# Rework of the seam between the norm and GRU passes: row normalisation, attention staging, early loads and tensor-engine filler matmuls

A Trainium2 kernel in raw Bass, reviewed for correctness before it was run.

## The reference

~~~python
import numpy as np
import jax
import jax.numpy as jnp
def _softmax(x, axis=-1):
    return jax.nn.softmax(x, axis=axis)
def _gelu(x):
    return jax.nn.gelu(x, approximate=True)
def _silu(x):
    return jax.nn.silu(x)
def _sigmoid(x):
    return jax.nn.sigmoid(x)
def _layernorm(x, axis=-1, eps=1e-05):
    m = jnp.mean(x, axis=axis, keepdims=True)
    v = jnp.var(x, axis=axis, keepdims=True)
    return (x - m) / jnp.sqrt(v + eps)
def _scatter_add(tgt, idx, src, axis=0):
    return tgt.at[idx].add(src)
def _segment_sum(src, seg, n):
    return jax.ops.segment_sum(src, seg, n)
kernel_name = 'mk_gnn_resnorm_d2_gnn_r64_b99cff'
def setup_inputs(seed: int=0):
    np.random.seed(seed)
    _w = jnp.asarray
    def _rec_inputs():
        import jax
        import jax.numpy as jnp
        _gk = jax.random.key(seed)
        x = -0.000202 + 1 * jax.random.normal(jax.random.fold_in(_gk, 1), (50000, 128), jnp.float32)
        src = jax.random.randint(jax.random.fold_in(_gk, 2), (25000,), 0, 50000, jnp.int32)
        dst = jax.random.randint(jax.random.fold_in(_gk, 3), (25000,), 0, 50000, jnp.int32)
        _o = jnp.argsort(dst, stable=True)
        src = src[_o]
        dst = dst[_o]
        return (x, src, dst)
    x, src, dst = _rec_inputs()
    def _L0_gnn_setup():
        import jax, jax.numpy as jnp
        import numpy as np
        from jax.ops import segment_sum
        N_NODES = 50000
        N_EDGES = 12500
        IN_DIM, HID_DIM, OUT_DIM = (128, 256, 128)
        def _glorot(key, shape):
            lim = np.sqrt(6.0 / (shape[0] + shape[1]))
            return jax.random.uniform(key, shape, jnp.float32, -lim, lim)
        def gcn_conv(x, W, b, src, dst, n_nodes):
            h = x @ W
            deg = segment_sum(jnp.ones_like(src, dtype=h.dtype), dst, num_segments=n_nodes) + 1.0
            dinv = jax.lax.rsqrt(deg)
            norm = dinv[src] * dinv[dst]
            msg = h[src] * norm[:, None]
            agg = segment_sum(msg, dst, num_segments=n_nodes)
            agg = agg + h * (dinv * dinv)[:, None]
            return agg + b
        key = jax.random.key(seed)
        ks = jax.random.split(key, 4)
        x = jax.random.normal(ks[0], (N_NODES, IN_DIM), jnp.float32)
        edge_index = jax.random.randint(ks[1], (2, N_EDGES), 0, N_NODES, jnp.int64)
        W1 = _glorot(ks[2], (IN_DIM, HID_DIM))
        b1 = jnp.zeros((HID_DIM,), jnp.float32)
        W2 = _glorot(ks[3], (HID_DIM, OUT_DIM))
        b2 = jnp.zeros((OUT_DIM,), jnp.float32)
        return {'x': x, 'edge_index': edge_index, 'W1': W1, 'b1': b1, 'W2': W2, 'b2': b2}
    _L0_gnn_all = _L0_gnn_setup()
    _L0_gnn_in = {k: v for k, v in _L0_gnn_all.items() if k in ('W1', 'b1', 'W2', 'b2')}
    del _L0_gnn_all
    def _L1_gnn_setup():
        import jax, jax.numpy as jnp
        import numpy as np
        N_NODES = 50000
        N_EDGES = 12500
        DIM = 128
        BN_EPS = 1e-05
        key = jax.random.key(seed)
        ks = jax.random.split(key, 12)
        d = DIM
        s = 1.0 / np.sqrt(d)
        x = jax.random.normal(ks[0], (N_NODES, d), dtype=jnp.float32)
        edge_index = jax.random.randint(ks[1], (2, N_EDGES), 0, N_NODES, dtype=jnp.int64)
        W_msg = jax.random.uniform(ks[2], (d, d), jnp.float32, -s, s)
        b_msg = jax.random.uniform(ks[3], (d,), jnp.float32, -s, s)
        sa = 1.0 / np.sqrt(2 * d)
        W_att = jax.random.uniform(ks[4], (2 * d, 1), jnp.float32, -sa, sa)
        b_att = jax.random.uniform(ks[5], (1,), jnp.float32, -sa, sa)
        W_ih = jax.random.uniform(ks[6], (3 * d, d), jnp.float32, -s, s)
        b_ih = jax.random.uniform(ks[7], (3 * d,), jnp.float32, -s, s)
        W_hh = jax.random.uniform(ks[8], (3 * d, d), jnp.float32, -s, s)
        b_hh = jax.random.uniform(ks[9], (3 * d,), jnp.float32, -s, s)
        gamma = jnp.ones((d,), jnp.float32)
        beta = jnp.zeros((d,), jnp.float32)
        return {'x': x, 'edge_index': edge_index, 'W_msg': W_msg, 'b_msg': b_msg, 'W_att': W_att, 'b_att': b_att, 'W_ih': W_ih, 'b_ih': b_ih, 'W_hh': W_hh, 'b_hh': b_hh, 'gamma': gamma, 'beta': beta}
    _L1_gnn_all = _L1_gnn_setup()
    _L1_gnn_in = {k: v for k, v in _L1_gnn_all.items() if k in ('W_msg', 'b_msg', 'W_att', 'b_att', 'W_ih', 'b_ih', 'W_hh', 'b_hh', 'gamma', 'beta')}
    del _L1_gnn_all
    return {'x': x, 'src': src, 'dst': dst, 'L0_gnn_W1': _L0_gnn_in['W1'], 'L0_gnn_b1': _L0_gnn_in['b1'], 'L0_gnn_W2': _L0_gnn_in['W2'], 'L0_gnn_b2': _L0_gnn_in['b2'], 'L1_gnn_W_msg': _L1_gnn_in['W_msg'], 'L1_gnn_b_msg': _L1_gnn_in['b_msg'], 'L1_gnn_W_att': _L1_gnn_in['W_att'], 'L1_gnn_b_att': _L1_gnn_in['b_att'], 'L1_gnn_W_ih': _L1_gnn_in['W_ih'], 'L1_gnn_b_ih': _L1_gnn_in['b_ih'], 'L1_gnn_W_hh': _L1_gnn_in['W_hh'], 'L1_gnn_b_hh': _L1_gnn_in['b_hh'], 'L1_gnn_gamma': _L1_gnn_in['gamma'], 'L1_gnn_beta': _L1_gnn_in['beta']}
def reference(x, src, dst, L0_gnn_W1, L0_gnn_b1, L0_gnn_W2, L0_gnn_b2, L1_gnn_W_msg, L1_gnn_b_msg, L1_gnn_W_att, L1_gnn_b_att, L1_gnn_W_ih, L1_gnn_b_ih, L1_gnn_W_hh, L1_gnn_b_hh, L1_gnn_gamma, L1_gnn_beta):
    import jax
    import jax.numpy as jnp
    def _L0_gnn_ref(x, edge_index, W1, b1, W2, b2):
        import jax, jax.numpy as jnp
        import numpy as np
        from jax.ops import segment_sum
        N_NODES = 50000
        N_EDGES = 12500
        IN_DIM, HID_DIM, OUT_DIM = (128, 256, 128)
        def _glorot(key, shape):
            lim = np.sqrt(6.0 / (shape[0] + shape[1]))
            return jax.random.uniform(key, shape, jnp.float32, -lim, lim)
        def gcn_conv(x, W, b, src, dst, n_nodes):
            h = x @ W
            deg = segment_sum(jnp.ones_like(src, dtype=h.dtype), dst, num_segments=n_nodes) + 1.0
            dinv = jax.lax.rsqrt(deg)
            norm = dinv[src] * dinv[dst]
            msg = h[src] * norm[:, None]
            agg = segment_sum(msg, dst, num_segments=n_nodes)
            agg = agg + h * (dinv * dinv)[:, None]
            return agg + b
        src, dst = (edge_index[0], edge_index[1])
        h = gcn_conv(x, W1, b1, src, dst, N_NODES)
        h = jax.nn.relu(h)
        out = gcn_conv(h, W2, b2, src, dst, N_NODES)
        return out
    def _L1_gnn_ref(x, edge_index, W_msg, b_msg, W_att, b_att, W_ih, b_ih, W_hh, b_hh, gamma, beta):
        import jax, jax.numpy as jnp
        import numpy as np
        N_NODES = 50000
        N_EDGES = 12500
        DIM = 128
        BN_EPS = 1e-05
        num_nodes, d = x.shape
        src = edge_index[0]
        dst = edge_index[1]
        xs = x[src]
        xd = x[dst]
        att = jax.nn.sigmoid(xs @ W_att[:d] + xd @ W_att[d:] + b_att)
        messages = (xs @ W_msg + b_msg) * att
        aggregated = jax.ops.segment_sum(messages, dst, num_segments=num_nodes)
        gi = aggregated @ W_ih.T + b_ih
        gh = x @ W_hh.T + b_hh
        i_r, i_z, i_n = jnp.split(gi, 3, axis=1)
        h_r, h_z, h_n = jnp.split(gh, 3, axis=1)
        r = jax.nn.sigmoid(i_r + h_r)
        z = jax.nn.sigmoid(i_z + h_z)
        n = jnp.tanh(i_n + r * h_n)
        h_new = (1.0 - z) * n + z * x
        mean = jnp.mean(h_new, axis=0)
        var = jnp.var(h_new, axis=0)
        return gamma * (h_new - mean) * jax.lax.rsqrt(var + BN_EPS) + beta
    edge_index = jnp.stack([src, dst])
    x = _layernorm(x + _L0_gnn_ref(x, edge_index, L0_gnn_W1, L0_gnn_b1, L0_gnn_W2, L0_gnn_b2), axis=-1)
    x = _layernorm(x + _L1_gnn_ref(x, edge_index, L1_gnn_W_msg, L1_gnn_b_msg, L1_gnn_W_att, L1_gnn_b_att, L1_gnn_W_ih, L1_gnn_b_ih, L1_gnn_W_hh, L1_gnn_b_hh, L1_gnn_gamma, L1_gnn_beta), axis=-1)
    return x
_drawn_inputs = setup_inputs
def setup_inputs(seed=0):
    import zlib
    import numpy as np
    out = dict(_drawn_inputs(seed))
    spreads = {'L0_gnn_b1': (0.0, 0.1),
     'L0_gnn_b2': (0.0, 0.1),
     'L1_gnn_gamma': (1.0, 0.2),
     'L1_gnn_beta': (0.0, 0.1)}
    factors = {'L1_gnn_b_msg': 8.0, 'L1_gnn_W_att': 3.107, 'L1_gnn_b_ih': 5.182, 'L1_gnn_b_hh': 6.134}
    for name, (base, spread) in spreads.items():
        noise = np.random.default_rng([zlib.crc32(name.encode()), seed]).standard_normal(out[name].shape)
        drawn = base * np.exp(spread * noise) if base else spread * noise
        out[name] = jnp.asarray(drawn.astype(out[name].dtype))
    for name, factor in factors.items():
        out[name] = (out[name] * factor).astype(out[name].dtype)
    return out
~~~

## The kernel before

This version passed the check below.

Parts that the change does not touch are left out, as marked.

~~~python
from contextlib import ExitStack
import concourse.bass as bass
import numpy as np
from concourse import mybir
N = 50000
E = 25000
D = 128
P = 128
J = 4
GN = J * P
NG = -(-N // GN)
NP = NG * GN
NT = NG * J
TAIL = N - (NG - 1) * GN
U = 4
KEPT = 54
FREE = NG - KEPT
PAIRS = 5
STEPPED = 2
OH_SLOTS = 2
ET = -(-E // P)
BATCHES = ET // (2 * PAIRS)
REST = ET // 2 - BATCHES * PAIRS
EP = ET * P
EL = EP + P
DM = D + 2
FAST_COLS = ((0, 172), (172, 170), (342, 170))
W = len(FAST_COLS)
WT = W * NG
WIDE = 2 * P
BACK = max(at - P * w for w, (at, n) in enumerate(FAST_COLS))
LATE = NG - 4
AD_CHUNKS = [min(P, NT - at) for at in range(0, NT, P)]
NOWHERE = 1000.0
PAD_DST = 65535
SKIP = 1 << 20
SURE = 1e30
LN_EPS = 1e-5
BN_EPS = 1e-5
ALU = mybir.AluOpType
ACT = mybir.ActivationFunctionType
AX_X = mybir.AxisListType.X
F32 = mybir.dt.float32
I32 = mybir.dt.int32
F16 = mybir.dt.float16
# ... lines 46 to 54 left out
SLOW = Mode([(P * j, P) for j in range(J)], P, [0] * J, [[(j, 0)] for j in range(J)], 1)
FAST = Mode(FAST_COLS, WIDE, [at - P * w for w, (at, n) in enumerate(FAST_COLS)],
            [[(w, P * (j - w)) for w in (j - 1, j) if 0 <= w < W] for j in range(J)], W)
class Group:
    def __init__(self, i, c, kept=None, unroll=U):
        self.i, self.c, self.unroll = i, c, unroll
        self.index = i * unroll + c
# ... lines 62 to 88 left out
def wait_all_dmas(eng, slots, n=1, groups=NG):
    for u, sem in enumerate(slots):
        eng.wait_ge(sem, 16 * n * len(range(u, groups, len(slots))))
def wait(eng, sem, value):
    if isinstance(value, int) and value <= 0:
        return
    eng.wait_ge(sem, value)
def in_register(eng, value):
    return value if isinstance(value, int) else eng.to_reg(value)
def run_pass(eng, step, lag, kept_only=False, unroll=U):
    def at(i, u, kept=None):
        def group_of(stage_lag):
            g = Group(i, u - stage_lag, kept, unroll)
# ... lines 102 to 115 left out
    for t in range(last * unroll, NG + lag):
        step(at(t // unroll, t % unroll))
def run_turns(eng, step, lag):
    def at(i, u):
        def turn_of(stage_lag):
# ... lines 121 to 131 left out
def build_gnn(nc, x, xT, src, dst, w1, b1, w2, b2, wmsg, bmsg, watt, batt, wih, bih, whh, bhh, gamma, beta, out):
    ctx = ExitStack()
    with ctx:
        def sb(name, shape, dt=F32):
            return ctx.enter_context(nc.sbuf_tensor(name, shape, dt))
        def sem(name):
            return ctx.enter_context(nc.semaphore(name))
        def sems(name, k):
            return [sem(f"{name}{u}") for u in range(k)]
        XP = nc.dram_tensor("XP", [NG, P, J * D], F32).ap()
        G2 = nc.dram_tensor("G2", [NG, P, J * D], F32).ap()
        MT = nc.dram_tensor("MT", [NG, P, J * DM], F32).ap()
        SUM = nc.dram_tensor("SUM", [NG, P, J * D], F32).ap()
        SUMM = nc.dram_tensor("SUMM", [NG, P, J * DM], F32).ap()
        OWN = nc.dram_tensor("OWN", [NG, P, J * D], F32).ap()
        YT = nc.dram_tensor("YT", [NG, P, GN], F32).ap()
        HT = nc.dram_tensor("HT", [FREE, P, GN], F32).ap()
        HN = nc.dram_tensor("HN", [FREE, P, GN], F32).ap()
        AD = nc.dram_tensor("AD", [NG, J, P], F32).ap()
        DQ = nc.dram_tensor("DQ", [NG, J, P], F32).ap()
# ... lines 152 to 162 left out
        bank = [ctx.enter_context(nc.psum_tensor(f"bank{b}", [P, 512], F32)) for b in range(8)]
# ... lines 164 to 182 left out
        ROWI = sb("ROWI", [P, WT], I32)
        LOC = sb("LOC", [P, J * NG])
        WD = sb("WD", [P, J * NG])
        DINV = sb("DINV", [P, NT])
        DSQ = sb("DSQ", [P, NT])
# ... lines 188 to 240 left out
        def early(name, shape, dt=F32):
            return first_steps.enter_context(nc.sbuf_tensor(name, shape, dt))
# ... lines 243 to 289 left out
        AD_ALL = DSQ
# ... lines 291 to 334 left out
        W_LOADS = 15
        CONSTS = 15
        ROUND = 16 * FREE // 4
# ... lines 338 to 397 left out
        def general_vector(dve, n, width, link):
            flag = dve.value_load(slow_i[0:1, 0:1], min_val=0, max_val=1)
            q = gen
            with dve.If(flag > 0):
                with dve.Fori(0, ET) as t:
# ... lines 403 to 417 left out
                    if n == 2:
                        dve.wait_ge(q["attd"], t * 16 + 16)
                        nc.vector.tensor_tensor(e_att[:, 0:1], e_msg[:, D:D + 1], e_tgt[:, D + 1:DM], ALU.add).then_inc(q["msg"], 1)
                        dve.wait_ge(q["msg"], t + 1)
                        dve.wait_ge(q["att"], t + 1)
                        nc.vector.tensor_scalar(e_msg[:, 0:width], e_msg[:, 0:width], e_att[:, 1:2], None, ALU.mult).then_inc(q["same"], 1)
                    else:
                        dve.wait_ge(q["place"], t * 3 + (3 * n * ET + 3))
                        nc.vector.tensor_copy(one_f[:, 1:2], one_f[:, 0:1]).then_inc(q["same"], 1)
                    dve.wait_ge(q["prod"], t + (n * ET + 1))
                    nc.vector.tensor_tensor(e_new[:, 0:width], e_sum[:, 0:width], bank[6][:, 0:width], ALU.add).then_inc(q["total"], 1)
                    dve.wait_ge(q["total"], t + (n * ET + 1))
                    if n == 2:
# ... lines 431 to 435 left out
        def _(sp):
# ... lines 437 to 449 left out
            with sp.Fori(0, KEPT) as i:
                sp.dma_start(keep[:, bass.ds(i * GN, GN)], x[bass.ds(i + FREE, 1)].rearrange("a p n -> (a p) n")).then_inc(kept_in, 16)
            def scale(group_of):
                if (g := group_of(0)) and not g.kept:
# ... lines 454 to 456 left out
                if g := group_of(3):
                    done, half = in_register(sp, g.done()), in_register(sp, g.done() - FREE)
                    wait(sp, s_done, done)
                    if g.kept:
                        wait(sp, s_half, half)
                    sp.dma_start(group_of_table(XP, g), scaled_in(g)).then_inc(scaled_st(g), 16)
            run_pass(sp, scale, 3, unroll=8)
            sp.wait_ge(ready, 1)
            general_clear(sp, 0, SUM, D, lambda: wait_scaled_stored(sp))
            sp.wait_ge(dq_st, 16 * len(AD_CHUNKS))
            def conv(group_of):
                if g := group_of(0):
                    k = g.slot(2)
# ... lines 470 to 472 left out
                if (g := group_of(0)) and not g.kept:
                    k = g.slot(4)
                    wait(sp, a_xbs, g.index if g.fixed and g.index < 4 else g.freed(4))
                    sp.dma_start(a_x[k], group_of_table(x, g)).then_inc(x_in[k], 16)
                if g := group_of(6):
# ... lines 478 to 486 left out
            general_clear(sp, 1, SUM, D, conv_stored)
            def norm(group_of):
                if g := group_of(0):
                    k = g.slot(4)
                    wait(sp, n_zz, g.freed(4))
                    if g.fixed and g.index < 4:
                        wait(sp, n_agg, g.index)
                    sp.dma_start(n_r[k], group_of_table(OWN, g)).then_inc(n_in[k], 16)
                if g := group_of(6):
                    k = g.slot(4)
                    wait(sp, n_trc, g.done())
                    sp.dma_start(group_of_table(YT, g), n_T[k]).then_inc(n_yst[k], 16)
                if g := group_of(8):
                    k = g.slot(8)
                    wait(sp, n_mc, g.done())
                    sp.dma_start(group_of_table(MT, g), n_m[k][:]).then_inc(n_mst[k], 16)
                    if not g.kept:
                        wait(sp, n_hk, g.done())
                        sp.dma_start(group_of_table(HN, g), n_h[g.slot(4)]).then_inc(h_st[g.slot(4)], 16)
            run_pass(sp, norm, 8, unroll=8)
            sp.wait_ge(n_ad, 1)
            for q, rows in enumerate(AD_CHUNKS):
                sp.dma_start(ad_rows[q * P:q * P + rows, :], n_r[0][0:rows, q * P:(q + 1) * P]).then_inc(ad_st, 16)
            def stored():
                wait_all_dmas(sp, n_yst)
                wait_all_dmas(sp, n_mst)
                sp.wait_ge(ad_st, 16 * len(AD_CHUNKS))
                wait_all_dmas(sp, h_st, 1, FREE)
            general_clear(sp, 2, SUMM, DM, stored)
            for k in range(2):
                sp.dma_start(c_y[k], YT[k:k + 1].rearrange("a p n -> (a p) n")).then_inc(c_iny[k], 16)
            def gru(group_of):
                if g := group_of(0):
                    k = g.slot(4)
                    wait(sp, c_sgs, g.index if g.fixed and g.index < 4 else g.freed(4))
                    sp.dma_start(c_ad[k], row_of_group(AD, g))\
                      .then_inc(c_ina[k], 16)
                if g := group_of(2):
                    k = g.slot(4)
                    wait(sp, c_ds, g.freed(4))
                    wait(sp, c_pz, g.freed(4))
                    if not (g.fixed and g.index < 2):
                        sp.dma_start(c_y[k], group_of_table(YT, g)).then_inc(c_iny[k], 16)
                    if not g.kept:
                        wait(sp, c_t1, g.freed(4))
                        sp.dma_start(c_hn[k], group_of_table(HN, g)).then_inc(h_in[k], 16)
                if (g := group_of(7)) and not g.kept:
                    k = g.slot(4)
                    wait(sp, c_hh, g.done())
                    sp.dma_start(group_of_table(HT, g), c_h[k]).then_inc(h_st[k], 16)
            run_pass(sp, gru, 7)
            wait_all_dmas(sp, h_st, 2, FREE)
            sp.wait_ge(c_sqs, FREE)
            def final(turn_of):
                if g := turn_of(0):
# ... lines 542 to 545 left out
                    if not g.kept:
                        sp.dma_start(o_h[k // 2], group_of_table(HT, g)).then_inc(h_in[k // 2], 16)
                    sp.dma_start(o_y[k], group_of_table(YT, g)).then_inc(o_iny[k], 16)
                if g := turn_of(14):
                    k = g.slot(8)
# ... lines 551 to 556 left out
        def _(pool):
            exact = dict(allow_small_or_imprecise_dtypes=True)
            nc.gpsimd.iota(col_h[:], [[1, NT], [0, 2]], base=0, channel_multiplier=0, **exact).then_inc(consts, 1)
            nc.gpsimd.iota(col_s[:], [[1, NT + 1]], base=-1, channel_multiplier=0, **exact).then_inc(consts, 1)
            nc.gpsimd.iota(bound_c[:, 0:1], [[0, 1]], base=FAST_COLS[0][0], channel_multiplier=GN, **exact).then_inc(consts, 1)
            nc.gpsimd.iota(bound_c[:, 1:2], [[0, 1]], base=FAST_COLS[1][0], channel_multiplier=GN, **exact).then_inc(consts, 1)
            nc.gpsimd.iota(bound_c[:, 2:3], [[0, 1]], base=FAST_COLS[2][0], channel_multiplier=GN, **exact).then_inc(consts, 1)
            nc.gpsimd.iota(bound_r[:, 0, :], [[GN, NG]], base=FAST_COLS[0][0], channel_multiplier=0, **exact).then_inc(consts, 1)
            nc.gpsimd.iota(bound_r[:, 1, :], [[GN, NG]], base=FAST_COLS[1][0], channel_multiplier=0, **exact).then_inc(consts, 1)
            nc.gpsimd.iota(bound_r[:, 2, :], [[GN, NG]], base=FAST_COLS[2][0], channel_multiplier=0, **exact).then_inc(consts, 1)
            nc.gpsimd.memset(ones[:], 1.0).then_inc(consts, 1)
            nc.gpsimd.iota(iota_b[:], [[1, BACK + WIDE]], base=-BACK, channel_multiplier=0, **exact).then_inc(consts, 1)
# ... lines 569 to 583 left out
            for arr, win in ((src, win_src), (dst, win_dst)):
                flat = arr.rearrange("(a b) -> a b", b=1)
                for w in range(W):
                    nc.gpsimd.indirect_dma_start(win[0:NG, w, :], None, flat,
                                                 bass.IndirectOffsetOnAxis(ap=start_i[0:NG, w:w + 1], axis=0)).then_inc(windows, 16)
            def gathers(n, rows, sums, sums_by_row, width, used_rows, stored):
                flag = pool.value_load(slow_i[0:1, 0:1], min_val=0, max_val=1)
                with pool.If(flag < 1):
# ... lines 592 to 600 left out
                    for u in range(4):
                        pool.wait_ge(landed[u], 16 * FAST.landings * (n + 1) * groups_of_slot(u, 4))
                with pool.If(flag > 0):
                    stored()
                general_pool(pool, n, rows, sums_by_row, width)
                with pool.If(flag > 0):
                    for index in range(NG):
# ... lines 608 to 610 left out
                        nc.gpsimd.dma_start(gath[k][:, :, 0:width],
                                            sums[index].rearrange("p (j d) -> p j d", d=width)).then_inc(landed[k], 16)
                    for u in range(4):
                        pool.wait_ge(landed[u], 16 * SLOW.landings * (n + 1) * groups_of_slot(u, 4))
# ... lines 615 to 619 left out
            def norm_rows_stored():
                wait_all_dmas(pool, n_yst)
                wait_all_dmas(pool, n_mst)
                pool.wait_ge(n_agg, NG)
            pool.wait_ge(ready, 1)
            pool.wait_ge(dinv_ready, 4)
            for part, rows in enumerate(AD_CHUNKS):
                nc.gpsimd.dma_start(dq_rows[part * P:part * P + rows, :], spare[3][0:rows, part * P:(part + 1) * P]).then_inc(dq_st, 16)
            pool.wait_ge(dq_st, 16 * len(AD_CHUNKS))
            gathers(0, xp_rows, SUM, sum_rows, D, a_agg, scaled_rows_stored)
            gathers(1, g2_rows, SUM, sum_rows, D, n_agg, conv_rows_stored)
# ... lines 631 to 641 left out
        def _(act):
# ... lines 643 to 654 left out
            act.wait_ge(dinv_ready, 1)
            act.wait_ge(kept_in, 16 * KEPT)
            def scale(group_of):
                if g := group_of(0):
# ... lines 659 to 663 left out
                    elif g.fixed and g.index == FREE:
                        wait(act, s_done, FREE)
                    wait(act, scaled_st(g), scaled_freed(g))
                    for j in range(3 if g.kept else 0, J):
# ... lines 668 to 672 left out
            wait_scaled_stored(act)
            def conv(group_of):
                if g := group_of(3):
                    k = g.slot(2)
# ... lines 677 to 686 left out
                        own = slice(j * D, (j + 1) * D)
                        last = nc.scalar.activation(a_g[k][:, own], bank[6 + g.slot(2)][:, own], ACT.Copy,
                                                    scale=DINV[:, bass.ds(g.index * J + j, 1)])
                    last.then_inc(a_gs, 1)
            run_pass(act, conv, 4)
            wait_all_dmas(act, a_st)
            wait_all_dmas(act, own_st)
            def norm(group_of):
                if g := group_of(2):
                    k = g.slot(4)
                    wait(act, n_var, g.done())
                    nc.scalar.activation(st_q[k][:], st_v[k][:], ACT.Sqrt, bias=eps_sb[:, 0:1], scale=1.0 / D).then_inc(n_root, 1)
                if g := group_of(3):
                    k = g.slot(4)
                    wait(act, n_rs, g.done())
                    wait(act, n_mst[g.slot(8)], g.dma_freed(8))
                    for j in range(J):
                        last = nc.scalar.activation(n_m[g.slot(8)][:, j * DM:j * DM + D], n_z[k][:, j * D:(j + 1) * D], ACT.Identity,
                                                    bias=st_m[k][:, j:j + 1], scale=st_r[k][:, j:j + 1])
                    last.then_inc(n_yy, 1)
                if g := group_of(5):
                    k = g.slot(4)
                    wait(act, n_tr, g.done())
                    wait(act, n_yst[k], g.dma_freed(4))
                    wait(act, n_mm, g.freed(4))
                    nc.scalar.activation(n_T[k], bank[2 + g.slot(2)][:], ACT.Copy).then_inc(n_trc, 1)
                g = group_of(7)
                if g and not (g.fixed and g.index >= LATE):
                    hidden(g)
            def hidden(g):
                k = g.slot(4)
                wait(act, n_hn, g.done())
                if not g.kept:
                    wait(act, h_st[k], g.dma_freed(4))
                nc.scalar.activation(kept(g) if g.kept else n_h[k], bank[6 + g.slot(2)][:], ACT.Copy).then_inc(n_hk, 1)
            run_pass(act, norm, 6, unroll=8)
            late = [Group(index // 8, index % 8, unroll=8) for index in range(LATE, NG)]
            for g in late[:2]:
                hidden(g)
            act.wait_ge(n_zz, NG)
            act.wait_ge(n_adt, 1)
            nc.scalar.activation(n_r[0], bank[3][:], ACT.Copy).then_inc(n_ad, 1)
            for g in late[2:]:
                hidden(g)
            nc.scalar.activation(p_q[0][:, 0:1], eps_sb[:, 0:1], ACT.Sigmoid)
            wait_all_dmas(act, n_yst)
            wait_all_dmas(act, n_mst)
            wait_all_dmas(act, h_st, 1, FREE)
            general_act(act, 2)
            def gru(group_of, mode):
                if g := group_of(4):
                    k = g.slot(2)
                    wait(act, c_pz, g.done())
                    wait(act, c_zd, g.freed(2))
# ... lines 741 to 745 left out
                if g := group_of(2):
                    k = g.slot(2)
                    wait(act, c_agg, g.done())
                    wait(act, c_pz, g.freed(2))
                    nc.scalar.activation(c_a[k], bank[k][:], ACT.Copy).then_inc(c_aT, 1)
                if g := group_of(3):
                    k = g.slot(2)
# ... lines 753 to 755 left out
                if g := group_of(0):
                    k = g.slot(4)
                    wait(act, c_ina[k], g.dma(4))
                    wait(act, landed[k], mode.gathered(2, g))
                    wait(act, c_oh, g.freed(2))
                    for w, (at, n) in enumerate(mode.cols):
# ... lines 762 to 783 left out
            act.wait_ge(c_hh, NG)
            wait_all_dmas(act, h_st, 2, FREE)
            def final(turn_of):
                if (g := turn_of(3)) and g.c % 2:
# ... lines 788 to 801 left out
        def _(dve):
# ... lines 803 to 933 left out
            last.then_inc(dinv_ready, 1)
            dve.wait_ge(kept_in, 16 * KEPT)
            run_pass(dve, scale, 0, kept_only=True, unroll=8)
            flag = dve.value_load(slow_i[0:1, 0:1], min_val=0, max_val=1)
# ... lines 938 to 944 left out
            row_b2 = b2_row[:].unsqueeze(1).to_broadcast([P, J, D])
            def by_tile(rows):
                return rows.rearrange("p (j d) -> p j d", j=J)
            def both_ways(step, lag, unroll=U):
                flag = dve.value_load(slow_i[0:1, 0:1], min_val=0, max_val=1)
                with dve.If(flag < 1):
# ... lines 951 to 953 left out
            def column(table, g, w):
                return table[:, bass.ds(g.index + w * NG, 1)]
            def conv(group_of, mode):
                if g := group_of(2):
                    k = g.slot(2)
# ... lines 959 to 993 left out
            def norm(group_of, mode):
                if g := group_of(2):
                    k = g.slot(4)
                    wait(dve, n_in[k], g.dma(4) + 16 * groups_of_slot(k, 4))
                    wait(dve, n_agg, g.done())
                    wait(dve, n_yy, g.freed(4))
                    nc.vector.tensor_tensor(n_z[k], bank[g.slot(2)][:], n_r[k], ALU.add).then_inc(n_zz, 1)
                if g := group_of(0):
                    wait(dve, n_agg, g.freed(2))
                    for w, shift in enumerate(mode.shifts):
                        last = nc.vector.tensor_scalar(onehot[g.slot(2)][:, w * mode.wide:(w + 1) * mode.wide],
                                                       iota_b[:, BACK - shift:BACK - shift + mode.wide],
                                                       column(LOC, g, w), column(WD, g, w), ALU.is_equal, ALU.mult)
                    last.then_inc(n_oh, 1)
                if g := group_of(2):
                    k = g.slot(4)
                    wait(dve, n_zz, g.done())
                    row_stats(g, lambda j: n_z[k][:, j * D:(j + 1) * D], n_s6, n_yy)
                normaliser(group_of(2), group_of(3), n_s6, n_sd, n_root, n_dq, n_var, n_rs)
                if g := group_of(7):
                    both = bank[4 + g.slot(2)][:, 0:2 * J].rearrange("p (j a) -> p j a", j=J)
                    wait(dve, n_mm, g.done())
                    nc.vector.tensor_copy(AD_ALL[:, bass.ds(g.index * J, J)], both[:, :, 1:2].rearrange("p j a -> p (j a)"))
                    nc.vector.tensor_tensor(by_tile(n_m[g.slot(8)][:])[:, :, D:DM], both,
                                            batt_sb[:].unsqueeze(1).to_broadcast([P, J, 2]), ALU.add).then_inc(n_mc, 1)
            def row_stats(g, rows_of, s6, used):
                k = g.slot(4)
                wait(dve, used, g.freed(4))
                for j in range(J):
                    last = nc.vector.bn_stats(st6[k][:, j, :], rows_of(j))
                last.then_inc(s6, 1)
            def normaliser(g, e, s6, sd, rooted_, dq, var, rs):
                if e:
                    k = e.slot(4)
                    wait(dve, rooted_, e.done())
                    nc.vector.reciprocal(st_r[k][:], st_q[k][:])
                    nc.vector.scalar_tensor_tensor(st_m[k][:], st_s[k][:], -0.5, st_q[k][:], ALU.mult, ALU.add).then_inc(dq, 1)
                if g:
                    k = g.slot(4)
# ... lines 1033 to 1035 left out
                    nc.vector.tensor_tensor(st_s[k][:], part[1], part[4], ALU.add)
                    nc.vector.tensor_tensor(st_v[k][:], part[2], part[5], ALU.add)
                    wait(dve, sd, g.i * (2 * g.unroll) + (2 * g.c + 1))
                    nc.vector.tensor_tensor(st_d[k][:], st_d[k][:], st_d[k][:], ALU.mult).then_inc(sd, 1)
                if e:
                    k = e.slot(4)
                    wait(dve, dq, e.done())
                    nc.vector.tensor_tensor(st_m[k][:], st_m[k][:], st_r[k][:], ALU.mult).then_inc(rs, 1)
                if g:
                    k = g.slot(4)
                    wait(dve, sd, g.i * (2 * g.unroll) + (2 * g.c + 2))
                    nc.vector.scalar_tensor_tensor(st_v[k][:], st_d[k][:], D / 4.0, st_v[k][:], ALU.mult, ALU.add).then_inc(var, 1)
            both_ways(norm, 7, unroll=8)
            general_vector(dve, 2, DM, link)
            wait_all_dmas(dve, n_yst)
            wait_all_dmas(dve, n_mst)
            wait_all_dmas(dve, h_st, 1, FREE)
            dve.wait_ge(n_hk, NG)
            def gru(group_of, mode):
                if g := group_of(1):
                    wait(dve, c_sgs, g.done())
                    wait(dve, c_agg, g.freed(2))
                    for w, (at, n) in enumerate(mode.cols):
                        last = nc.vector.scalar_tensor_tensor(onehot[g.slot(2)][:, at:at + n], iota_b[:, BACK:BACK + n],
                                                              column(LOC, g, w), c_sg[g.slot(2)][:, at:at + n],
# ... lines 1061 to 1072 left out
                if g := group_of(4):
                    k = g.slot(2)
                    wait(dve, c_ns, g.done())
                    nc.vector.scalar_tensor_tensor(c_r[k], c_y[g.slot(4)], -1.0, c_t[k], ALU.add, ALU.subtract).then_inc(c_ds, 1)
                    wait(dve, c_ds, g.done())
                    wait(dve, c_zs, g.done())
                    nc.vector.tensor_tensor(c_r[k], c_r[k], c_z[k], ALU.mult).then_inc(c_zd, 1)
                    wait(dve, c_zd, g.done())
                    if not g.kept:
                        wait(dve, h_st[g.slot(4)], g.dma_freed(4) + ROUND)
                        wait(dve, c_sqs, g.freed(4))
                    n = TAIL if g.fixed and g.index == NG - 1 else GN
# ... lines 1085 to 1089 left out
            def batch_map():
# ... lines 1091 to 1096 left out
                link(nc.vector.scalar_tensor_tensor(bn[:, 4:5], bn[:, 1:2], 1.0 / N, bn[:, 4:5], ALU.mult, ALU.subtract))
                nc.vector.tensor_scalar(bn[:, 2:3], bn[:, 4:5], 0.0, None, ALU.max).then_inc(bn_v, 1)
                dve.wait_ge(bn_r, 1)
                link(nc.vector.reciprocal(bn[:, 4:5], bn[:, 3:4]))
# ... lines 1101 to 1109 left out
            with dve.If(flag > 0):
                run_pass(dve, lambda group_of: gru(group_of, SLOW), 4)
                batch_map()
            wait_all_dmas(dve, h_st, 2, FREE)
            def final(turn_of):
                if g := turn_of(2):
# ... lines 1116 to 1150 left out
        def _(pe):
# ... lines 1152 to 1175 left out
            nc.tensor.matmul(bank[7][:, 0:D], ones[:], wm_sb[:], start=True, stop=True)
            nc.tensor.matmul(bank[7][:, D:D + 2], ones[:], watt_sb[:], start=True, stop=True).then_inc(fold_steps, 1)
            pe.wait_ge(held_steps, 1)
            nc.tensor.matmul(bank[5][:, 0:1], ones[0:NG, :], held[0:NG, :], start=True, stop=True).then_inc(held_steps, 1)
            pe.wait_ge(windows_f, 1)
            for win, b in ((win_sf, 3), (win_loc, 4)):
# ... lines 1182 to 1184 left out
            pe.wait_ge(fold_steps, 2)
            nc.tensor.transpose(bank[1][:, 0:D], wa_sb[:], ident[:]).then_inc(fold_steps, 1)
            pe.wait_ge(fold_steps, 4)
            nc.tensor.matmul(bank[6][:, 0:3 * D], waT_sb[:], wih_sb[:], start=True, stop=True).then_inc(fold_steps, 1)
            pe.wait_ge(run_steps, 3)
            for w in range(W):
                last = nc.tensor.transpose(bank[7][:, w * NG:(w + 1) * NG], win_wd[0:NG, w, :], ident[0:NG, 0:NG])
            last.then_inc(run_steps, 1)
            pe.wait_ge(dinv_ready, 2)
            for part, rows in enumerate(AD_CHUNKS):
                last = nc.tensor.transpose(bank[2][0:rows, part * P:(part + 1) * P], DSQ[:, part * P:part * P + rows], ident[:])
            last.then_inc(dinv_ready, 1)
            pe.wait_ge(fold_steps, 6)
            pe.wait_ge(ready, 1)
            general_tensor(pe, 0, D)
            def both_ways(step, lag, unroll=U, end=lambda: None):
                flag = pe.value_load(slow_i[0:1, 0:1], min_val=0, max_val=1)
                with pe.If(flag < 1):
                    run_pass(pe, lambda group_of: step(group_of, FAST), lag, unroll=unroll)
                    end()
                with pe.If(flag > 0):
                    run_pass(pe, lambda group_of: step(group_of, SLOW), lag, unroll=unroll)
                    end()
            def conv(group_of, mode):
                if g := group_of(1):
                    k = g.slot(2)
                    wait(pe, a_trc, g.freed(2))
                    wait(pe, a_oh, g.done())
                    wait(pe, landed[g.slot(4)], mode.gathered(0, g))
                    for w, (at, n) in enumerate(mode.cols):
                        last = nc.tensor.matmul(bank[k][:, at:at + n], gath[g.slot(4)][:, w, 0:D], onehot[k][:, at:at + n],
# ... lines 1216 to 1221 left out
                    for h in range(2):
                        last = nc.tensor.matmul(bank[2 + 2 * k + h][:], w1_sb[:, h * P:(h + 1) * P], a_T[k], start=True, stop=True)
                    last.then_inc(a_hid, 1)
                if g := group_of(3):
                    k = g.slot(2)
                    wait(pe, a_relu, g.done())
                    wait(pe, a_gs, g.freed(2))
                    for j in range(J):
                        for h, rows in enumerate((a_h0, a_h1)):
                            last = nc.tensor.matmul(bank[6 + k][:, j * D:(j + 1) * D], rows[k][:, j * P:(j + 1) * P],
                                                    w2_sb[:, h, :], start=(h == 0), stop=(h == 1))
                    last.then_inc(a_out, 1)
            both_ways(conv, 3)
            pe.wait_ge(a_gs, NG)
            general_tensor(pe, 1, D)
            def recurrent(g):
                wait(pe, n_hk, g.freed(2))
                nc.tensor.matmul(bank[6 + g.slot(2)][:], whh_sb[:, 2 * D:3 * D], n_T[g.slot(4)], start=True, stop=True).then_inc(n_hn, 1)
            def norm(group_of, mode):
                if g := group_of(0):
                    k = g.slot(2)
                    wait(pe, n_zz, g.freed(2))
                    wait(pe, n_oh, g.done())
                    wait(pe, landed[g.slot(4)], mode.gathered(1, g))
                    for j, parts in enumerate(mode.parts):
                        for i, (w, at) in enumerate(parts):
                            first = w * mode.wide + at
                            last = nc.tensor.matmul(bank[k][:, j * D:(j + 1) * D], onehot[k][:, first:first + P],
                                                    gath[g.slot(4)][:, w, 0:D], start=(i == 0), stop=(i == len(parts) - 1))
                    last.then_inc(n_agg, 1)
                if g := group_of(4):
                    k = g.slot(2)
                    wait(pe, n_yy, g.done())
                    wait(pe, n_trc, g.freed(2))
                    for j in range(J):
                        last = nc.tensor.transpose(bank[2 + k][:, j * P:(j + 1) * P], n_m[g.slot(8)][:, j * DM:j * DM + D], ident[:])
                    last.then_inc(n_tr, 1)
                if g := group_of(6):
                    y = n_T[g.slot(4)]
                    wait(pe, n_trc, g.done())
                    if not (g.fixed and g.index >= LATE):
                        recurrent(g)
                    wait(pe, n_mc, g.freed(2))
                    for j in range(J):
                        last = nc.tensor.matmul(bank[4 + g.slot(2)][:, 2 * j:2 * j + 2], y[:, j * P:(j + 1) * P], watt_sb[:], start=True, stop=True)
# ... lines 1267 to 1280 left out
            general_tensor(pe, 2, DM)
            def gru(group_of, mode):
                g = group_of(0)
                if g and g.fixed and g.index == 0 and mode is FAST:
                    pe.wait_ge(n_ad, 1)
                    for k in range(2):
                        pe.wait_ge(c_iny[k], 16)
                        nc.tensor.matmul(bank_r[k][:], whh_sb[:, 0:D], c_y[k], start=True, stop=False)
                        nc.tensor.matmul(bank_z[k][:], whh_sb[:, D:2 * D], c_y[k], start=True, stop=False)
                if g := group_of(3):
                    k = g.slot(2)
                    y, a = c_y[g.slot(4)], c_a[k]
                    early_part = mode is FAST and g.fixed and g.index < 2
                    wait(pe, c_iny[g.slot(4)], g.dma(4))
                    wait(pe, c_rs, g.freed(2))
                    if not early_part:
                        nc.tensor.matmul(bank_r[k][:], whh_sb[:, 0:D], y, start=True, stop=False)
                    wait(pe, c_aT, g.done())
                    nc.tensor.matmul(bank_r[k][:], wc_sb[:, 0:D], a, start=False, stop=True).then_inc(c_pr, 1)
                    wait(pe, c_t2, g.freed(2))
                    nc.tensor.matmul(bank_n[k][:], wc_sb[:, 2 * D:3 * D], a, start=True, stop=True).then_inc(c_pi, 1)
                    wait(pe, c_zs, g.freed(2))
                    if not early_part:
                        nc.tensor.matmul(bank_z[k][:], whh_sb[:, D:2 * D], y, start=True, stop=False)
                    nc.tensor.matmul(bank_z[k][:], wc_sb[:, D:2 * D], a, start=False, stop=True).then_inc(c_pz, 1)
                if g := group_of(1):
                    k = g.slot(2)
                    wait(pe, c_aT, g.freed(2))
                    wait(pe, c_oh, g.done())
                    wait(pe, landed[g.slot(4)], mode.gathered(2, g))
                    for w, (at, n) in enumerate(mode.cols):
                        last = nc.tensor.matmul(bank[k][:, at:at + n], gath[g.slot(4)][:, w, 0:D], onehot[k][:, at:at + n],
                                                start=True, stop=True)
                    last.then_inc(c_agg, 1)
            both_ways(gru, 3)
            for gates in (c_aT, c_rs, c_t1, c_t2, c_zs):
                pe.wait_ge(gates, NG)
            def final(turn_of):
                if g := turn_of(1):
                    k = g.slot(8)
                    out_bank = bank[k]
                    wait(pe, o_iny[k], g.dma(8) + (scaled_stored(k) if k >= 4 else 0))
                    wait(pe, o_oo, g.freed(8))
                    for part in (o_y[k], o_t[g.slot(4)]):
                        if part is o_t[g.slot(4)]:
                            wait(pe, o_q, g.done())
                        for j in range(J):
                            tile = slice(j * P, (j + 1) * P)
                            last = nc.tensor.matmul(out_bank[:, tile], part[:, tile], ident[:], is_transpose=True,
                                                    start=part is o_y[k] and j == 0, stop=part is o_t[g.slot(4)] and j == J - 1,
# ... lines 1331 to 1333 left out
_INS = ["x", "xT", "src", "dst", "W1", "b1", "W2", "b2", "W_msg", "b_msg", "W_att", "b_att", "W_ih", "b_ih", "W_hh", "b_hh", "gamma", "beta"]
def kernel(**inputs):
# ... lines 1336 to 1354 left out
    args = [nc.dram_tensor(f"in_{k}", arrays[k].shape, mybir.dt.from_np(arrays[k].dtype), kind="ExternalInput").ap() for k in _INS]
    result = nc.dram_tensor("out_y", [NG, P, J * D], F32, kind="ExternalOutput").ap()
# ... lines 1357 to 1361 left out
~~~

## The change

The change shortens the tail of the norm pass and the start of the GRU pass. The last two groups' normalised rows move from the scalar engine to the vector engine, the last attention-column steps and two hidden copies come later, and the attention rows are staged in `n_h[3]` and stored with two DMAs instead of four. That lets the first two `c_y` loads start before the norm stores have all landed. Filler matmuls into idle banks keep the tensor engine's clock up before conv, at the end of norm and before the final pass.

~~~diff
--- before.py
+++ after.py
@@ -29,8 +29,9 @@
 WT = W * NG
 WIDE = 2 * P
 BACK = max(at - P * w for w, (at, n) in enumerate(FAST_COLS))
 LATE = NG - 4
+OWN_ROWS = NG - 2
 AD_CHUNKS = [min(P, NT - at) for at in range(0, NT, P)]
 NOWHERE = 1000.0
 PAD_DST = 65535
 SKIP = 1 << 20
@@ -503,19 +504,23 @@
                     if not g.kept:
                         wait(sp, n_hk, g.done())
                         sp.dma_start(group_of_table(HN, g), n_h[g.slot(4)]).then_inc(h_st[g.slot(4)], 16)
             run_pass(sp, norm, 8, unroll=8)
+            sp.wait_ge(n_zz, NG)
+            for k in range(2):
+                sp.wait_ge(n_yst[k], 16)
+                sp.dma_start(c_y[k], YT[k:k + 1].rearrange("a p n -> (a p) n")).then_inc(c_iny[k], 16)
             sp.wait_ge(n_ad, 1)
-            for q, rows in enumerate(AD_CHUNKS):
-                sp.dma_start(ad_rows[q * P:q * P + rows, :], n_r[0][0:rows, q * P:(q + 1) * P]).then_inc(ad_st, 16)
+            whole = len(AD_CHUNKS) - 1
+            sp.dma_start(ad_rows[0:whole * P, :].rearrange("(q p) c -> p q c", p=P),
+                         n_h[3][:, 0:whole * P].rearrange("p (q c) -> p q c", c=P)).then_inc(ad_st, 16)
+            sp.dma_start(ad_rows[whole * P:NT, :], n_h[3][0:AD_CHUNKS[-1], whole * P:GN]).then_inc(ad_st, 16)
             def stored():
                 wait_all_dmas(sp, n_yst)
                 wait_all_dmas(sp, n_mst)
-                sp.wait_ge(ad_st, 16 * len(AD_CHUNKS))
+                sp.wait_ge(ad_st, 32)
                 wait_all_dmas(sp, h_st, 1, FREE)
             general_clear(sp, 2, SUMM, DM, stored)
-            for k in range(2):
-                sp.dma_start(c_y[k], YT[k:k + 1].rearrange("a p n -> (a p) n")).then_inc(c_iny[k], 16)
             def gru(group_of):
                 if g := group_of(0):
                     k = g.slot(4)
                     wait(sp, c_sgs, g.index if g.fixed and g.index < 4 else g.freed(4))
@@ -695,9 +700,9 @@
                 if g := group_of(2):
                     k = g.slot(4)
                     wait(act, n_var, g.done())
                     nc.scalar.activation(st_q[k][:], st_v[k][:], ACT.Sqrt, bias=eps_sb[:, 0:1], scale=1.0 / D).then_inc(n_root, 1)
-                if g := group_of(3):
+                if (g := group_of(3)) and not (g.fixed and g.index >= OWN_ROWS):
                     k = g.slot(4)
                     wait(act, n_rs, g.done())
                     wait(act, n_mst[g.slot(8)], g.dma_freed(8))
                     for j in range(J):
@@ -710,9 +715,12 @@
                     wait(act, n_yst[k], g.dma_freed(4))
                     wait(act, n_mm, g.freed(4))
                     nc.scalar.activation(n_T[k], bank[2 + g.slot(2)][:], ACT.Copy).then_inc(n_trc, 1)
                 g = group_of(7)
-                if g and not (g.fixed and g.index >= LATE):
+                if g and not (g.fixed and g.index >= LATE - 2):
+                    hidden(g)
+                g = group_of(10)
+                if g and g.fixed and LATE - 2 <= g.index < LATE:
                     hidden(g)
             def hidden(g):
                 k = g.slot(4)
                 wait(act, n_hn, g.done())
@@ -722,11 +730,11 @@
             run_pass(act, norm, 6, unroll=8)
             late = [Group(index // 8, index % 8, unroll=8) for index in range(LATE, NG)]
             for g in late[:2]:
                 hidden(g)
-            act.wait_ge(n_zz, NG)
+            wait_all_dmas(act, h_st, 1, FREE)
             act.wait_ge(n_adt, 1)
-            nc.scalar.activation(n_r[0], bank[3][:], ACT.Copy).then_inc(n_ad, 1)
+            nc.scalar.activation(n_h[3], bank[3][:], ACT.Copy).then_inc(n_ad, 1)
             for g in late[2:]:
                 hidden(g)
             nc.scalar.activation(p_q[0][:, 0:1], eps_sb[:, 0:1], ACT.Sigmoid)
             wait_all_dmas(act, n_yst)
@@ -1009,9 +1017,23 @@
                     k = g.slot(4)
                     wait(dve, n_zz, g.done())
                     row_stats(g, lambda j: n_z[k][:, j * D:(j + 1) * D], n_s6, n_yy)
                 normaliser(group_of(2), group_of(3), n_s6, n_sd, n_root, n_dq, n_var, n_rs)
-                if g := group_of(7):
+                if (g := group_of(3)) and g.fixed and g.index >= OWN_ROWS:
+                    k = g.slot(4)
+                    wait(dve, n_rs, g.done())
+                    wait(dve, n_mst[g.slot(8)], g.dma_freed(8))
+                    wait(dve, n_yy, g.index)
+                    for j in range(J):
+                        last = nc.vector.tensor_scalar(n_m[g.slot(8)][:, j * DM:j * DM + D], n_z[k][:, j * D:(j + 1) * D],
+                                                       st_r[k][:, j:j + 1], st_m[k][:, j:j + 1], ALU.mult, ALU.add)
+                    last.then_inc(n_yy, 1)
+                g = group_of(7)
+                if g is None or g.fixed and g.index >= NG - 7:
+                    g = group_of(8)
+                    if g and g.fixed and g.index < NG - 7:
+                        g = None
+                if g:
                     both = bank[4 + g.slot(2)][:, 0:2 * J].rearrange("p (j a) -> p j a", j=J)
                     wait(dve, n_mm, g.done())
                     nc.vector.tensor_copy(AD_ALL[:, bass.ds(g.index * J, J)], both[:, :, 1:2].rearrange("p j a -> p (j a)"))
                     nc.vector.tensor_tensor(by_tile(n_m[g.slot(8)][:])[:, :, D:DM], both,
@@ -1044,9 +1066,9 @@
                 if g:
                     k = g.slot(4)
                     wait(dve, sd, g.i * (2 * g.unroll) + (2 * g.c + 2))
                     nc.vector.scalar_tensor_tensor(st_v[k][:], st_d[k][:], D / 4.0, st_v[k][:], ALU.mult, ALU.add).then_inc(var, 1)
-            both_ways(norm, 7, unroll=8)
+            both_ways(norm, 8, unroll=8)
             general_vector(dve, 2, DM, link)
             wait_all_dmas(dve, n_yst)
             wait_all_dmas(dve, n_mst)
             wait_all_dmas(dve, h_st, 1, FREE)
@@ -1196,11 +1218,15 @@
             last.then_inc(dinv_ready, 1)
             pe.wait_ge(fold_steps, 6)
             pe.wait_ge(ready, 1)
             general_tensor(pe, 0, D)
-            def both_ways(step, lag, unroll=U, end=lambda: None):
+            def busy(n, b, width):
+                for _ in range(n):
+                    nc.tensor.matmul(bank[b][:, 0:width], ident[:], whh_sb[:, 0:width], start=True, stop=True)
+            def both_ways(step, lag, unroll=U, begin=lambda: None, end=lambda: None):
                 flag = pe.value_load(slow_i[0:1, 0:1], min_val=0, max_val=1)
                 with pe.If(flag < 1):
+                    begin()
                     run_pass(pe, lambda group_of: step(group_of, FAST), lag, unroll=unroll)
                     end()
                 with pe.If(flag > 0):
                     run_pass(pe, lambda group_of: step(group_of, SLOW), lag, unroll=unroll)
@@ -1230,9 +1256,13 @@
                         for h, rows in enumerate((a_h0, a_h1)):
                             last = nc.tensor.matmul(bank[6 + k][:, j * D:(j + 1) * D], rows[k][:, j * P:(j + 1) * P],
                                                     w2_sb[:, h, :], start=(h == 0), stop=(h == 1))
                     last.then_inc(a_out, 1)
-            both_ways(conv, 3)
+            def conv_begin():
+                pe.wait_ge(s_half, KEPT)
+                wait_scaled_stored(pe)
+                busy(5, 7, 3 * D)
+            both_ways(conv, 3, begin=conv_begin)
             pe.wait_ge(a_gs, NG)
             general_tensor(pe, 1, D)
             def recurrent(g):
                 wait(pe, n_hk, g.freed(2))
@@ -1250,8 +1280,11 @@
                                                     gath[g.slot(4)][:, w, 0:D], start=(i == 0), stop=(i == len(parts) - 1))
                     last.then_inc(n_agg, 1)
                 if g := group_of(4):
                     k = g.slot(2)
+                    if mode is FAST and g.fixed and g.index >= NG - 3:
+                        pe.wait_ge(n_zz, g.index)
+                        busy(3, (g.index - 1) % 2, P)
                     wait(pe, n_yy, g.done())
                     wait(pe, n_trc, g.freed(2))
                     for j in range(J):
                         last = nc.tensor.transpose(bank[2 + k][:, j * P:(j + 1) * P], n_m[g.slot(8)][:, j * DM:j * DM + D], ident[:])
@@ -1314,8 +1347,9 @@
                     last.then_inc(c_agg, 1)
             both_ways(gru, 3)
             for gates in (c_aT, c_rs, c_t1, c_t2, c_zs):
                 pe.wait_ge(gates, NG)
+            busy(4, 7, 3 * D)
             def final(turn_of):
                 if g := turn_of(1):
                     k = g.slot(8)
                     out_bank = bank[k]
~~~

## The check

The check is the build for the chip, then a run in the instruction-level simulator with its race detector on. The run must end, and the outputs must be finite and agree with the reference within bounds. The ways it can end:

A. it passes
B. a data race: two accesses to the same memory (SBUF, PSUM or DRAM) that nothing orders, a PSUM bank conflict among them
C. a semaphore race: a wait that different increments can meet, or an increment or clear that is not ordered with a wait and can change what the wait sees
D. deadlock or hang: instructions wait on each other for ever, whether the build finds the cycle, the simulator stops, or the run times out
E. NaN or inf turns up in an output or on the way
F. wrong values: finite, but they differ from the reference by more than the check allows
G. a read of memory that was never written or still holds another tile's data, or an access out of bounds
H. the build refuses the kernel: no space, an operand or instruction that the hardware rules do not allow, or a check of the builder such as low-precision accumulation
I. the chip stops the program with an error

## The review, before the run

Numbers: NG = 98, FREE = 44, LATE = 94, OWN_ROWS = 96, AD_CHUNKS = [128, 128, 128, 8]. With unroll 8 the norm tail runs as fixed steps from t = 96.

**Filler in the norm pass (least trusted).** At PE step t, `group_of(4)` is group t-4. For g >= 95 the code does `pe.wait_ge(n_zz, g.index)` and then `busy(3, (g.index - 1) % 2, P)`. Banks 0 and 1 hold the aggregates: group g's matmuls write `bank[g % 2]`, and DVE reads that bank in the `n_zz` add. PE aggregates group t at step t, so 96 (bank 0) and 97 (bank 1) are already in place at t = 99.

- g = 95, t = 99: the wait is n_zz >= 95, so only group 94's add is known to be done. The filler writes `bank[0][:, 0:128]`, which holds group 96's sum. Group 96's add needs n_zz >= 97.
- Other waits that could order it: at t = 98 PE waits for n_yy of 94, n_trc of 92, n_hk of 90 and n_mc of 90. All of these come from ACT step 97 or DVE step 97. Group 96's add opens DVE step 98. The wait on n_yy of 95 comes after the filler. Nothing orders the PE write against the DVE read of bank 0.
- g = 96, t = 100: n_zz >= 96 alone is too weak for bank 1. However, PE step 99 waited for n_mc of 91, which DVE now posts at step 99 after group 97's add, so this one is ordered.
- g = 97: n_zz >= 97 covers bank 0.

In practice ACT's step 97 probably delays PE until the add has finished, so the values may come out right. The order is still missing, and the accesses share a bank and all quadrants. The PSUM page of the Trainium skill says a TensorE write and a VectorE read on one bank and quadrant must be guarded by a semaphore.

**n_yy from two engines.** ACT posts 0..95, DVE posts 96 and 97. `wait(dve, n_yy, g.index)` serialises them, so every count has one meaning. `tensor_scalar` with mult then add equals the ACT scale and bias form. `n_rs` and `n_mst` are waited for.

**n_mc shift.** Groups up to 90 stay at stage 7. t = 98 gives None, and t = 99..105 give 91..97. Lag 8 covers 105. PE's n_mc of 91 at t = 99 needs only PE steps up to 97, so there is no cycle.

**hidden.** 92 and 93 run at ACT t = 102 and 103, inside lag 6. The n_hk order is unchanged, and `recurrent(94)` waits for 92. No deadlock.

**Staging in n_h[3].** Only groups below 44 use `n_h`. ACT waits for all `h_st` before writing. The DMA maps row q*128+p from partition p, columns q*128+c, as before. Two DMAs give 32, matching `sp.wait_ge(ad_st, 32)`.

**Early c_y loads.** SP has passed n_mc and n_trc for all groups and waits for n_zz = NG and `n_yst[k]` >= 16. This is safe if `c_y` reuses `n_r`, which the staging move suggests; the allocation is not shown. The c_iny counts are unchanged.

**Other fillers.** `conv_begin` uses bank 7 after s_half >= KEPT, which follows DVE's set-up. The filler before final follows the NG waits on every gate. Both are followed by PE writes with start=True.

**Numerics and build.** The filler is [128, 128] by at most 384 fp32 columns, within one bank. No new dtype appears.

Chances: A 21%, B 67%, C 2%, D 3%, E 1%, F 3%, G 1%, H 1%, I 1%.

Forecast: B

## The result

The version failed with a data race.

~~~text
PsumBankConflict: PSUM bank conflict (core 0): PE WRITE(bank0) and the earlier DVE READ(bank0) both use PSUM bank 0, partitions 0-31, and nothing orders them: the earlier instruction is DVE instruction #2989 and engine PE is only synchronized with DVE instructions through #2988. Two engines may not access one 2048-byte PSUM bank within the same 32-partition quadrant at the same time, reads included and whether or not their bytes overlap (here partitions 0-127 on DVE and 0-127 on PE): the bank is one single-ported RAM per partition and the hardware does not arbitrate. On trn2 the NEFF runs to completion and NRT reports TRAINIUM_NC_ERROR_TYPE_PSUM_COLLISION (NRT_EXEC_COMPLETED_WITH_ERR, code 1004), a colliding read can return corrupted data and a colliding Activation or DVE write is mostly dropped; measured for every pairing of a PE write, an Activation read or write and a DVE read or write in one block, clean across quadrants and across banks. Order the two with a semaphore wait, or put them on different banks. (neuron-cc's scheduler fences such pairs, in a pass concourse does not run; Tile serializes the accesses to each PSUM bank.)
Prior Instruction I-15519 : DVE TensorTensor wait:S[n_yy]>=93 out=[dt.float32@page23_set:[[520, 128], [1, 512]]] in=[dt.float32@bank0_set:[[512, 128], [1, 512]], dt.float32@page27_set:[[520, 128], [1, 512]]] op=AluOpType.add  update:S[n_zz]++1
Current Instruction I-22729 :  PE Matmult wait:S[n_zz]>=95 out=[dt.float32@bank0_set:[[512, 128], [1, 128]]] in=[dt.float32@whh_sb_set:[[384, 128], [1, 128]], dt.float32@ident_set:[[128, 128], [1, 128]]] start_tensor_calc=True stop_tensor_calc=True tile_size=(128, 128) tile_position=(0, 0) 
~~~

## The repair

A later version passed the same check. Against the failing version:

~~~diff
--- before.py
+++ after.py
@@ -1276,20 +1276,20 @@
                     for j, parts in enumerate(mode.parts):
                         for i, (w, at) in enumerate(parts):
                             first = w * mode.wide + at
                             last = nc.tensor.matmul(bank[k][:, j * D:(j + 1) * D], onehot[k][:, first:first + P],
                                                     gath[g.slot(4)][:, w, 0:D], start=(i == 0), stop=(i == len(parts) - 1))
                     last.then_inc(n_agg, 1)
                 if g := group_of(4):
                     k = g.slot(2)
                     if mode is FAST and g.fixed and g.index >= NG - 3:
-                        pe.wait_ge(n_zz, g.index)
-                        busy(3, (g.index - 1) % 2, P)
+                        pe.wait_ge(n_zz, NG - 1)
+                        busy(3, NG % 2, P)
                     wait(pe, n_yy, g.done())
                     wait(pe, n_trc, g.freed(2))
                     for j in range(J):
                         last = nc.tensor.transpose(bank[2 + k][:, j * P:(j + 1) * P], n_m[g.slot(8)][:, j * DM:j * DM + D], ident[:])
                     last.then_inc(n_tr, 1)
                 if g := group_of(6):
                     y = n_T[g.slot(4)]
                     wait(pe, n_trc, g.done())
                     if not (g.fixed and g.index >= LATE):
~~~

## Why

**The lines.** In PE's norm step, the block for `group_of(4)` gained:

`pe.wait_ge(n_zz, g.index)`
`busy(3, (g.index - 1) % 2, P)`

`busy` issues `nc.tensor.matmul(bank[b][:, 0:width], ...)`. Here the group index g is 95, 96 or 97 (NG = 98) and b is 0 or 1. Those banks hold the aggregates: PE writes group g's sum into `bank[g % 2]` at `group_of(0)`. DVE reads it at `group_of(2)` in the `n_z` add, which posts `n_zz`.

**The trip that fails.** Group 95 reaches stage 4 at step 99. Its filler waits for `n_zz` >= 95 and writes `bank[0][:, 0:128]`. By then PE has already aggregated group 96 into bank 0, at step 96. The bank is free again only after group 96's add, which is the 97th increment of `n_zz`. The wait is two increments short. It follows a stage-4 group, while the bank's contents have moved on to group 96.

The wait adds no order at all here. Reading `freed(2)` as index - 1, PE's aggregate of group 97 at step 97 had already waited for `n_zz` >= 96.

**The message.** The PE instruction waits for `S[n_zz]>=95` and writes 128 columns of bank 0. The DVE instruction is a TensorTensor add that waits for `S[n_yy]>=93` and reads all 512 columns of bank 0. The `Group` methods are left out, but `wait(dve, n_yy, g.freed(4))` with `freed(4)` as index - 3 gives group 96, and the bank's parity agrees.

That add opens DVE step 98. The DVE instruction before it, waits aside and by the printed order of the step, is group 90's `n_mc` add at the end of step 97. At step 98 PE waits for that count (`wait(pe, n_mc, g.freed(2))` with g = 92). This fits "only synchronized with DVE instructions through #2988", with the add as #2989.

**The other two trips.** Group 96 at step 100 writes bank 1, which group 97's add reads at DVE step 99. The wait for 96 does not cover that add. At step 99, however, PE waited for `n_mc` of group 91, which DVE now posts at step 99 after the add, so the trip is ordered by another count. Group 97 at step 101 waits for 97 and writes bank 0, which is sufficient.

**The repair.** `pe.wait_ge(n_zz, NG - 1)` waits for 97, so group 96's add is complete before the first filler. No later group is aggregated into bank 0. This line cures the reported conflict by adding a true dependency.

`busy(3, NG % 2, P)` always picks bank 0. It changes only the trip of group 96, since the other two already used bank 0. It makes the one wait sufficient for all three trips, without leaning on `n_mc`.

The wait closes no cycle, as the passing run shows. By its own waits, group 96's add needs `n_agg` of group 96 from PE step 96, an earlier `n_yy` and a load. The repaired version passed with this as its only difference. So the move of rows to DVE, the `n_h[3]` staging, the early `c_y` loads and the other fillers needed no change for this check.

**Not settled.** The failing run stopped on missing order, so it does not show whether its values would have come out right. Whether the new wait alone, with the old bank choice, would pass is not run; by the count above it should.

## On a chip

Yes, if the timing lets the two overlap: the PSUM page of the Trainium skill says a TensorE write and a VectorE read in one bank and quadrant raise `PSUM_COLLISION` (status 1004) and that colliding readers mostly get wrong data. By the code, a filler that ran ahead of the add would also replace group 96's first 128 columns with columns of `whh_sb`. How often either would happen on a chip is not shown.

## The review in hindsight

The review found the fault and chose the right letter. The deciding step was to ask which group's sum lay in bank 0 when group 95's filler ran, rather than which group the filler belonged to: "Group 96's add needs n_zz >= 97." It then went through PE's step 98 waits, found that all ended at step 97 of ACT or DVE, and saw that the add "opens DVE step 98". The tool's #2988 and #2989 fit this.

One slip did not matter. "the wait is n_zz >= 95, so only group 94's add is known to be done" overlooks the aggregate of group 97 at PE step 97, whose `wait(pe, n_zz, g.freed(2))` had already established 96. The filler's wait was therefore redundant, a stronger sign than the one given.

"In practice ACT's step 97 probably delays PE until the add has finished" is an estimate that nothing printed tests: the run stopped on missing order and no timings are shown. No count puts the end of ACT's step 97 after the add, so an overlap could not be ruled out, and the review rightly did not rest its forecast on it.

## What to carry to other kernels

When extra work is written into a buffer that a pipeline rotates, find the last group written there in the writing engine's program order and check that the extra write waits for every reader of that group. The index of the stage that hosts the extra work may lag behind by several groups. Check too whether the new wait exceeds what the engine has already waited for on that semaphore; if it does not, it orders nothing new. A filler whose result is discarded still needs this on PSUM, because the Trainium skill's PSUM page has engines collide by bank and quadrant.
